# A change to a kernel

A Trainium2 kernel in Tile. Each change is traced through the code before it is run; then its result is given, and at the end why.

## The inputs

From the reference program:

~~~python
kernel_name = 'mk_gnn_preln_d1_gnn_r8_57709c'
_drawn_inputs = setup_inputs
def setup_inputs(seed: int=0):
    np.random.seed(seed)
    _w = jnp.asarray
    def _rec_inputs():
        import jax
        import jax.numpy as jnp
        _gk = jax.random.key(seed)
        x = -0.0003713 + 1 * jax.random.normal(jax.random.fold_in(_gk, 1), (12500, 128), jnp.float32)
        src = jax.random.randint(jax.random.fold_in(_gk, 2), (200000,), 0, 12500, jnp.int32)
        dst = jax.random.randint(jax.random.fold_in(_gk, 3), (200000,), 0, 12500, jnp.int32)
        _o = jnp.argsort(dst, stable=True)
        src = src[_o]
        dst = dst[_o]
        return (x, src, dst)
    x, src, dst = _rec_inputs()
    def _L0_gnn_setup():
        import jax, jax.numpy as jnp
        import numpy as np
        N, E, D, H = (12500, 75000, 128, 512)
        key = jax.random.key(seed)
        ks = jax.random.split(key, 9)
        s = 0.05
        return {'z': jax.random.normal(ks[0], (N, D), dtype=jnp.float32), 'edge_index': jax.random.randint(ks[1], (2, E), 0, N, dtype=jnp.int64), 'Wg': jax.random.normal(ks[2], (D, D), dtype=jnp.float32) * s, 'Ws': jax.random.normal(ks[3], (D, D), dtype=jnp.float32) * s, 'bg': jnp.zeros((D,), dtype=jnp.float32), 'W1': jax.random.normal(ks[4], (D, H), dtype=jnp.float32) * s, 'b1': jnp.zeros((H,), dtype=jnp.float32), 'W2': jax.random.normal(ks[5], (H, H), dtype=jnp.float32) * s, 'b2': jnp.zeros((H,), dtype=jnp.float32), 'W3': jax.random.normal(ks[6], (H, D), dtype=jnp.float32) * s, 'b3': jnp.zeros((D,), dtype=jnp.float32)}
    _L0_gnn_all = _L0_gnn_setup()
    _L0_gnn_in = {k: v for k, v in _L0_gnn_all.items() if k in ('Wg', 'Ws', 'bg', 'W1', 'b1', 'W2', 'b2', 'W3', 'b3')}
    del _L0_gnn_all
    return {'x': x, 'src': src, 'dst': dst, 'L0_gnn_Wg': _L0_gnn_in['Wg'], 'L0_gnn_Ws': _L0_gnn_in['Ws'], 'L0_gnn_bg': _L0_gnn_in['bg'], 'L0_gnn_W1': _L0_gnn_in['W1'], 'L0_gnn_b1': _L0_gnn_in['b1'], 'L0_gnn_W2': _L0_gnn_in['W2'], 'L0_gnn_b2': _L0_gnn_in['b2'], 'L0_gnn_W3': _L0_gnn_in['W3'], 'L0_gnn_b3': _L0_gnn_in['b3']}
def setup_inputs(seed=0):
    import zlib
    import numpy as np
    out = dict(_drawn_inputs(seed))
    spreads = {'L0_gnn_bg': (0.0, 0.1),
     'L0_gnn_b1': (0.0, 0.1),
     'L0_gnn_b2': (0.0, 0.1),
     'L0_gnn_b3': (0.0, 0.1)}
    factors = {}
    for name, (base, spread) in spreads.items():
        noise = np.random.default_rng([zlib.crc32(name.encode()), seed]).standard_normal(out[name].shape)
        drawn = base * np.exp(spread * noise) if base else spread * noise
        out[name] = jnp.asarray(drawn.astype(out[name].dtype))
    for name, factor in factors.items():
        out[name] = (out[name] * factor).astype(out[name].dtype)
    return out
~~~

## The kernel

This version passes the check below.

~~~python
from contextlib import ExitStack
import concourse.bass as bass
import concourse.tile as tile
from concourse import mybir
from concourse._compat import with_exitstack
F32 = mybir.dt.float32
BF16 = mybir.dt.bfloat16
I32 = mybir.dt.int32
U8 = mybir.dt.uint8
AF = mybir.ActivationFunctionType
ALU = mybir.AluOpType
AX = mybir.AxisListType
PSUM = bass.MemoryType.PSUM
P = 128
EPS = 1e-5
CPR = 16
BLK = 512
PIECE = 14
GRP = 8
NRAW = 10
RAW0 = 256
STEP = 40
AHEAD = 48
SLOW0 = 160
EACH = 72
TOGETHER = 4
LOADS = 32
LATE = 12
LEAD = 16
QUICK = 1376
WINDOWS = ((0, 144), (1496, 88), (1536, 56), (1552, 40))
W_RAW = 160
W_MAX = max(W_RAW, *(w for _, w in WINDOWS))
NCOPY = 4
GPIECE = 16
GAHEAD = 3
def windowed(ctx, tc, x, src, dst, Wg, Ws, bg, W1, b1, W2, b2, W3, b3, out, flag):
    nc = tc.nc
    N, D = x.shape
    (E,) = src.shape
    H = W1.shape[1]
    HM = H // P
    NT = -(-N // P)
    NP = NT * P
    ROW = CPR * P
    NROW = -(-E // ROW)
    FULL = E // ROW
    REST = E - FULL * ROW
    NCH = -(-E // P)
    LAST = E - (NCH - 1) * P
    NCOL = NROW * CPR
    RAW1 = RAW0 + NRAW * STEP
    per = N * P // E
    assert D == P and H % P == 0 and per * E == N * P and RAW0 % GRP == STEP % GRP == 0
    assert all(c % GRP == 0 for c, _ in WINDOWS) and RAW1 <= WINDOWS[1][0]
    def raw(c):
        return RAW0 <= c < RAW1 and (c - RAW0) % STEP < GRP
    slow, n = [], 0
    for c in range(SLOW0, NCH - 12):
        if raw(c):
            continue
        if n <= 0:
            slow.append(c)
            n = EACH
        else:
            n -= 1
    def first(w, span=per):
        return (span - w) // 2
    def window(c):
        if raw(c):
            return per * (c - c % GRP) + first(W_RAW, per * GRP), W_RAW
        w = [w for c0, w in WINDOWS if c0 <= c][-1]
        return per * c + first(w), w
    blocks, n = [], 0
    for w in [BLK] * (N // BLK - 1) + [BLK // 2] + [P] * 2 + [P - 16]:
        blocks.append((n, w))
        n += w
    blocks.append((n, N - n))
    assert 0 < N - n <= P
    dram = ctx.enter_context(tc.tile_pool(name="dram", bufs=1, space=bass.MemoryType.DRAM))
    const = ctx.enter_context(tc.tile_pool(name="const", bufs=1))
    raws = ctx.enter_context(tc.tile_pool(name="raws", bufs=1))
    rows_one = ctx.enter_context(tc.tile_pool(name="rows_one", bufs=4))
    rows_in = ctx.enter_context(tc.tile_pool(name="rows_in", bufs=AHEAD))
    ps_c = ctx.enter_context(tc.tile_pool(name="ps_c", bufs=1, space=PSUM))
    ps_a = ctx.enter_context(tc.tile_pool(name="ps_a", bufs=2, space=PSUM))
    ps_m = ctx.enter_context(tc.tile_pool(name="ps_m", bufs=3, space=PSUM))
    ps_b = ctx.enter_context(tc.tile_pool(name="ps_b", bufs=1, space=PSUM))
    ps_t = ctx.enter_context(tc.tile_pool(name="ps_t", bufs=1, space=PSUM))
    rsrc = const.tile([P, NRAW, GRP], I32, name="rsrc")
    rdst = const.tile([P, NRAW, GRP], I32, name="rdst")
    for t, a in ((rsrc, src), (rdst, dst)):
        a = a[RAW0 * P : RAW1 * P].rearrange("(u e) -> u e", u=NRAW)[:, : GRP * P]
        for u0, u1 in ((0, 1), (1, NRAW)):
            nc.sync.dma_start(t[:, u0:u1], a[u0:u1].rearrange("u (p k) -> p u k", p=P))
    jp = const.tile([P, P], I32, name="jp")
    nc.gpsimd.iota(jp, pattern=[[1, P]], base=0, channel_multiplier=-1)
    lane_i = const.tile([P, W_MAX], I32, name="lane_i")
    nc.gpsimd.iota(lane_i, pattern=[[1, W_MAX]], base=0, channel_multiplier=0)
    row_i = const.tile([P, NROW], I32, name="row_i")
    nc.gpsimd.iota(row_i, pattern=[[per * CPR, NROW]], base=0, channel_multiplier=0)
    q_i = const.tile([P, CPR], I32, name="q_i")
    nc.gpsimd.iota(q_i, pattern=[[per, CPR]], base=first(WINDOWS[0][1]), channel_multiplier=0)
    raw_rows = []
    for g in range(NRAW):
        t = raws.tile([P, GRP, D], F32, name=f"raw{g}")
        for j in range(GRP):
            nc.gpsimd.indirect_dma_start(
                out=t[:, j, :], out_offset=None, in_=x,
                in_offset=bass.IndirectOffsetOnAxis(ap=rsrc[:, g, j : j + 1], axis=0),
            )
        raw_rows.append(t)
    ident = const.tile([P, P], F32, name="ident")
    nc.vector.tensor_scalar(ident, jp, 0.0, None, op0=ALU.is_equal)
    ones = const.tile([P, P], BF16, name="ones")
    nc.vector.memset(ones, 1.0)
    eps = const.tile([P, 1], F32, name="eps")
    nc.vector.memset(eps, EPS)
    shared = ps_c.tile([P, BLK], F32, name="shared")
    lane, row_f = shared[:, :W_MAX], shared[:, W_MAX : W_MAX + NROW]
    stats_raw = shared[:, BLK - 2 * NRAW * GRP :].rearrange("p (s c) -> p s c", s=2)
    assert W_MAX + NROW + 2 * NRAW * GRP <= BLK
    nc.vector.tensor_copy(lane, lane_i)
    htab = dram.tile([NP, D], F32, name="htab")
    scol = const.tile([P, NCOL], I32, name="scol")
    dloc = const.tile([P, NCOL], F32, name="dloc")
    def spread(f, k):
        return f[:, :, None].to_broadcast([P, k, D])
    def centre(pool, xt, k, stats, bufs=2):
        nc.vector.tensor_reduce(stats[:, 0], xt, AX.X, ALU.add)
        nc.vector.scalar_tensor_tensor(xt, spread(stats[:, 0], k), -1.0 / D, xt, op0=ALU.mult, op1=ALU.add)
        sq = pool.tile([P, k, D], F32, name=f"sq{k}", bufs=bufs)
        nc.scalar.activation(sq, xt, AF.Square)
        nc.vector.tensor_reduce(stats[:, 1], sq, AX.X, ALU.add)
    def factors(stats):
        nc.scalar.activation(stats[:, 1], stats[:, 1], AF.Sqrt, bias=eps, scale=1.0 / D)
        nc.vector.reciprocal(stats[:, 1], stats[:, 1])
    def scale(h, xt, k, stats):
        nc.vector.scalar_tensor_tensor(h, xt, 0.0, spread(stats[:, 1], k), op0=ALU.max, op1=ALU.mult)
    with tc.tile_pool(name="setup", bufs=1) as sp, tc.tile_pool(name="ln", bufs=2) as ln:
        def indices(name, a, pad, keep):
            r = sp.tile([NROW, ROW], I32, name="idx_raw")
            nc.vector.memset(r, pad)
            even = FULL // 16 * 16
            for s0, s1 in ((0, even), (even, FULL)):
                if s1 > s0:
                    nc.scalar.dma_start(r[s0:s1, :], a[s0 * ROW : s1 * ROW].rearrange("(p e) -> p e", e=ROW))
            nc.scalar.dma_start(r[FULL : FULL + 1, :REST], a[FULL * ROW : E].rearrange("(p e) -> p e", p=1))
            rf = sp.tile([NROW, ROW], F32, name="idx_f")
            nc.vector.tensor_copy(rf, r)
            for q0 in range(0, CPR, 4):
                p = ps_m.tile([P, 4, P], F32, name="pm")
                for q in range(4):
                    nc.tensor.transpose(p[:, q, :NROW], rf[:, (q0 + q) * P : (q0 + q + 1) * P], ident[:NROW, :NROW])
                keep(q0, p[:, :, :NROW].rearrange("p q r -> p r q"))
        def by_row(t):
            return t.rearrange("p (r q) -> p r q", q=CPR)
        def keep_src(q0, p):
            nc.vector.tensor_copy(by_row(scol)[:, :, q0 : q0 + 4], p)
        def keep_dst(q0, p):
            nc.vector.tensor_tensor(
                by_row(dloc)[:, :, q0 : q0 + 4], p, by_row(low)[:, :, q0 : q0 + 4], op=ALU.subtract
            )
        pieces = [(0, 4), (4, PIECE - 4)] + [(t, min(PIECE, NT - t)) for t in range(PIECE, NT, PIECE)]
        for i, (t0, k) in enumerate(pieces):
            xt = ln.tile([P, PIECE, D], F32, name="xt", bufs=3)
            whole = min(N - t0 * P, k * P) // P
            rest = min(N - t0 * P, k * P) - whole * P
            if rest:
                nc.vector.memset(xt[:, whole, :], 0.0)
            nc.sync.dma_start(xt[:, :whole, :], x[t0 * P : (t0 + whole) * P, :].rearrange("(t p) d -> p t d", p=P))
            if rest:
                nc.sync.dma_start(xt[:rest, whole, :], x[(t0 + whole) * P : N, :])
            if i == 1:
                indices("src", src, 0, keep_src)
            stats = ps_a.tile([P, BLK], F32, name="agg")[:, : 2 * k].rearrange("p (s t) -> p s t", s=2)
            xt = xt[:, :k]
            centre(ln, xt, k, stats)
            factors(stats)
            h = ln.tile([P, PIECE, D], F32, name="h")
            scale(h[:, :k], xt, k, stats)
            nc.sync.dma_start(htab[t0 * P : (t0 + k) * P, :].rearrange("(t p) d -> p t d", p=P), h[:, :k])
        low = sp.tile([P, NCOL], F32, name="low")
        nc.vector.tensor_copy(row_f, row_i)
        nc.vector.tensor_tensor(
            by_row(low), row_f[:, :, None].to_broadcast([P, NROW, CPR]), q_i[:, None, :].to_broadcast([P, NROW, CPR]),
            op=ALU.add,
        )
        for c0, w in WINDOWS[1:]:
            v = low[:, c0:]
            nc.vector.tensor_scalar(v, v, float(first(w) - window(c0 - 1)[0] + per * (c0 - 1)), None, op0=ALU.add)
        indices("dst", dst, 2 * N, keep_dst)
        steps, at = (t[:, RAW0:RAW1].rearrange("p (u k) -> p u k", k=STEP) for t in (dloc, low))
        nc.vector.scalar_tensor_tensor(
            steps[:, :, :GRP], rdst, float(first(WINDOWS[0][1]) - first(W_RAW, per * GRP)),
            at[:, :, :1].to_broadcast([P, NRAW, GRP]), op0=ALU.add, op1=ALU.subtract,
        )
    wg = const.tile([P, D], F32, name="wg")
    nc.scalar.dma_start(wg, Wg)
    ws = const.tile([P, D], F32, name="ws")
    nc.scalar.dma_start(ws, Ws)
    w1 = const.tile([P, H], F32, name="w1")
    nc.scalar.dma_start(w1, W1)
    w2 = const.tile([P, HM, H], F32, name="w2")
    nc.scalar.dma_start(w2, W2.rearrange("(k p) f -> p k f", p=P))
    w3 = const.tile([P, HM, D], F32, name="w3")
    nc.scalar.dma_start(w3, W3.rearrange("(k p) f -> p k f", p=P))
    bgc = const.tile([P, 1], F32, name="bgc")
    nc.scalar.dma_start(bgc, bg.rearrange("(p o) -> p o", o=1))
    b1c = const.tile([P, HM], F32, name="b1c")
    b2c = const.tile([P, HM], F32, name="b2c")
    for m in range(HM):
        nc.scalar.dma_start(b1c[:, m : m + 1], b1[m * P : (m + 1) * P].rearrange("(p o) -> p o", o=1))
        nc.scalar.dma_start(b2c[:, m : m + 1], b2[m * P : (m + 1) * P].rearrange("(p o) -> p o", o=1))
    b3c = const.tile([P, 1], F32, name="b3c")
    nc.scalar.dma_start(b3c, b3.rearrange("(p o) -> p o", o=1))
    total = const.tile([1, len(blocks)], F32, name="total")
    ed = ctx.enter_context(tc.tile_pool(name="ed", bufs=3))
    ml = ctx.enter_context(tc.tile_pool(name="ml", bufs=2))
    rows_t, ohs, acc = {}, {}, {}
    class pe:
        def matmul(*a, **k):
            tc.keep_in_program_order(nc.tensor.matmul(*a, **k))
        def transpose(*a, **k):
            tc.keep_in_program_order(nc.tensor.transpose(*a, **k))
    def flat(t):
        return t.rearrange("p a b -> p (a b)")
    def sp_dma(*a):
        tc.keep_in_program_order(nc.sync.dma_start(*a))
    def gather(c):
        r = rows_in.tile([P, D], F32, name="rows")
        nc.gpsimd.indirect_dma_start(
            out=r, out_offset=None, in_=htab,
            in_offset=bass.IndirectOffsetOnAxis(ap=scol[:, c : c + 1], axis=0),
        )
        rows_t[c] = r
    ROWB = 4 * D
    hbytes = htab.rearrange("n d -> (n d)").bitcast(U8)
    at_i = const.tile([len(slow), P], I32, name="at_i")
    for i, c in enumerate(slow):
        nc.scalar.dma_start(at_i[i : i + 1, :], src[c * P : (c + 1) * P].rearrange("(o p) -> o p", o=1))
    place = const.tile([len(slow), P], I32, name="place")
    nc.vector.tensor_scalar(place, at_i, float(ROWB), None, op0=ALU.mult)
    class act:
        def activation(*a, **k):
            tc.keep_in_program_order(nc.scalar.activation(*a, **k))
        def copy(*a):
            tc.keep_in_program_order(nc.scalar.copy(*a))
    def row_loads():
        for i, c in enumerate(slow):
            r = rows_one.tile([P, D], F32, name="srows")
            rows_t[c] = r
            rb = r.bitcast(U8)
            for p0 in range(0, P, LOADS):
                loads, vs = nc.values_load_multi_w_load_instructions(
                    place[i : i + 1, p0 : p0 + LOADS], engines=[mybir.EngineType.SP], min_val=0,
                    max_val=(N - 1) * ROWB,
                    skip_runtime_bounds_check_because="src holds rows of x, as the indirect DMAs take it to",
                )
                for ld in loads:
                    tc.keep_in_program_order(ld)
                for p, v in enumerate(vs, p0):
                    sp_dma(rb[p : p + 1, :], hbytes[bass.ds(v, ROWB)].rearrange("(o b) -> o b", o=1))
                    if (p + 1) % TOGETHER == 0:
                        yield
    def raw_stats(i):
        return stats_raw[:, :, i * GRP : (i + 1) * GRP]
    def raw_scaled(i):
        h = raw_rows[i]
        scale(h, h, GRP, raw_stats(i))
        for j in range(GRP):
            rows_t[RAW0 + i * STEP + j] = h[:, j]
    OHS = 4
    PITCH = WINDOWS[0][1] + per * (GRP - 1)
    oh_bufs = [const.tile([P, GRP, PITCH], F32, name=f"oh{i}") for i in range(OHS)]
    oh_w = [WINDOWS[0][1]] * OHS
    for t in oh_bufs:
        nc.vector.memset(t, 0.0)
    counts = {}
    def onehot(g):
        k = min(GRP, NCH - g * GRP)
        lo, w = window(g * GRP)
        is_raw = raw(g * GRP)
        oh = ed.tile([P, GRP, W_RAW], F32, name="ohr", bufs=2) if is_raw else oh_bufs[g % OHS]
        if not is_raw and w < oh_w[g % OHS]:
            nc.vector.memset(oh[:, :, w : oh_w[g % OHS]], 0.0)
            oh_w[g % OHS] = w
        nc.vector.tensor_tensor(
            oh[:, :k, :w], lane[:, None, :w].to_broadcast([P, k, w]),
            dloc[:, g * GRP : g * GRP + k][:, :, None].to_broadcast([P, k, w]), op=ALU.is_equal,
        )
        ohs[g] = oh
        step, n = (oh.shape[2], w) if is_raw else (PITCH - per, w + per * (k - 1))
        cnt = ed.tile([P, PITCH], BF16, name="cnt", bufs=16)
        part, row, col = oh.ap
        shifted = bass.AP(tensor=oh.tensor, offset=oh.offset, ap=[part, [col[0], n], [step * col[0], k]])
        with nc.allow_low_precision(reason="whole numbers up to the chunks of a group"):
            nc.vector.tensor_reduce(cnt[:, :n], shifted, AX.X, ALU.add)
        counts[g] = (lo, n, cnt)
    reach = [[] for _ in blocks]
    for c in range(NCH):
        lo, w = window(c)
        for b, (n, m) in enumerate(blocks):
            if lo < n + m and lo + w > n:
                reach[b].append(c)
    rds = {}
    def count(b):
        n, m = blocks[b]
        dg = flat(ps_m.tile([P, 4, P], F32, name="pm"))
        groups = sorted({c // GRP for c in reach[b]})
        for g in groups:
            lo, w, cnt = counts[g]
            a0, a1 = max(lo, n), min(lo + w, n + m)
            pe.matmul(
                dg[:, a0 - n : a1 - n], ones, cnt[:, a0 - lo : a1 - lo], start=(g == groups[0]), stop=(g == groups[-1]),
                skip_group_check=True,
            )
        rd = ml.tile([P, BLK], F32, name="rd", bufs=3)
        nc.vector.tensor_scalar(rd[:, :m], dg[:, :m], 1.0, None, op0=ALU.max)
        nc.vector.tensor_reduce(total[:, b : b + 1], dg[:1, :m], AX.X, ALU.add)
        nc.vector.reciprocal(rd[:, :m], rd[:, :m])
        rds[b] = rd
    across = [[c for c in reach[b] if c in reach[b + 1]] for b in range(len(blocks) - 1)] + [[]]
    inside = [[c for c in cs if c not in across[b] and (b == 0 or c not in across[b - 1])] for b, cs in enumerate(reach)]
    assert all(sum(c in cs for cs in across + inside) == 1 for c in range(NCH))
    edge = {}
    def edge_span(b):
        spans = [window(c) for c in across[b]]
        return min(lo for lo, _ in spans), max(lo + w for lo, w in spans)
    def add(c):
        rows, oh = rows_t.pop(c), ohs[c // GRP][:, c % GRP]
        lo, w = window(c)
        b = min(b for b, cs in enumerate(reach) if c in cs)
        n, m = blocks[b]
        if c in across[b]:
            e0, e1 = edge_span(b)
            if c == across[b][0]:
                edge[b] = ps_b.tile([P, BLK], F32, name="edge")
            pe.matmul(
                edge[b][:, lo - e0 : lo - e0 + w], rows, oh[:, :w], start=(c == across[b][0]),
                stop=(c == across[b][-1]), skip_group_check=True,
            )
            if c == across[b][-1]:
                sums = ed.tile([P, BLK], F32, name="sums", bufs=2)
                act.copy(sums[:, : e1 - e0], edge.pop(b)[:, : e1 - e0])
                edges[b] = sums
            return
        a0, a1 = max(lo, n), min(lo + w, n + m)
        if b not in acc:
            acc[b] = ps_a.tile([P, BLK], F32, name="agg")
            start = True
        else:
            start = False
        pe.matmul(
            acc[b][:, a0 - n : a1 - n], rows, oh[:, a0 - lo : a1 - lo], start=start,
            stop=(c == inside[b][-1] and not across[b]), skip_group_check=True,
        )
    edges = {}
    def merge(b):
        e0, e1 = edge_span(b)
        sums = edges.pop(b)
        for i in (b, b + 1):
            n, m = blocks[i]
            a0, a1 = max(e0, n), min(e1, n + m)
            new = i not in acc
            if new:
                acc[i] = ps_a.tile([P, BLK], F32, name="agg")
            pe.matmul(
                acc[i][:, a0 - n : a1 - n], ident, sums[:, a0 - e0 : a1 - e0], start=new, stop=(i == b),
                skip_group_check=True,
            )
    owns, hTs, xss, stores = {}, {}, {}, []
    def own(s):
        n0 = s * BLK
        n = min(BLK, N - n0)
        k = -(-n // P)
        hb = ml.tile([P, BLK // P, D], F32, name="hb", bufs=2)
        sp_dma(hb[:, :k], htab[n0 : n0 + k * P, :].rearrange("(t p) d -> p t d", p=P))
        owns[s] = hb
    def own_turned(s):
        k = -(-min(BLK, N - s * BLK) // P)
        hb = owns.pop(s)
        pt = ps_t.tile([P, BLK // P, P], F32, name="pt")
        for t in range(k):
            pe.transpose(pt[:, t, :], hb[:, t, :], ident)
        hT = ml.tile([P, BLK], F32, name="hT")
        act.copy(hT[:, : k * P], pt[:, :k, :].rearrange("p t n -> p (t n)"))
        hTs[s] = hT
    def own_part(b):
        n0, n = blocks[b]
        whole = n // P
        if n == BLK:
            xb = ml.tile([P, BLK // P, D], F32, name="xb")
        else:
            xb = ml.tile([P, -(-n // P), D], F32, name=f"xs{b}", bufs=1)
        if whole:
            sp_dma(xb[:, :whole, :], x[n0 : n0 + whole * P, :].rearrange("(t p) d -> p t d", p=P))
        if n > whole * P:
            sp_dma(xb[: n - whole * P, whole, :], x[n0 + whole * P : n0 + n, :])
        xss[b] = xb
    h0s, h1s, h2s, h3s = {}, {}, {}, {}
    def costs(b):
        n = blocks[b][1]
        return n, 4 * (n / 2400 + 0.003), 0.5 + n / 1200
    def wide(b):
        return (P, 2) if blocks[b][1] <= P else (BLK, 1)
    def part0(b):
        n, mm, hop = costs(b)
        s, off = divmod(blocks[b][0], BLK)
        if n == BLK:
            own_part(b)
        yield 0, 0
        mT = ml.tile([P, BLK], F32, name="mT")
        nc.vector.tensor_tensor(mT[:, :n], acc[b][:, :n], rds.pop(b)[:, :n], op=ALU.mult)
        yield mm, 0
        p0 = flat(ps_m.tile([P, 4, P], F32, name="pm"))
        pe.matmul(p0[:, :n], ws, hTs[s][:, off : off + n], start=True, stop=False)
        yield mm, n / 90
        pe.matmul(p0[:, :n], wg, mT[:, :n], start=False, stop=True)
        h0s[b] = ml.tile([P, BLK], F32, name="h0")
        act.activation(h0s[b][:, :n], p0[:, :n], AF.Relu, bias=bgc)
    def part1(b, spread):
        n, mm, hop = costs(b)
        size, bufs = wide(b)
        h0, h1s[b] = h0s.pop(b), ml.tile([P, HM, size], F32, name=f"h1_{size}", bufs=bufs)
        for m in range(HM):
            if spread and m > 1:
                yield 0, 0
            yield mm, hop if m == 0 else 0
            p1 = flat(ps_m.tile([P, 4, P], F32, name="pm"))
            pe.matmul(p1[:, :n], w1[:, m * P : (m + 1) * P], h0[:, :n], start=True, stop=True)
            act.activation(h1s[b][:, m, :n], p1[:, :n], AF.Tanh, bias=b1c[:, m : m + 1])
    def part2(b):
        n, mm, hop = costs(b)
        size, bufs = wide(b)
        h1, h2s[b] = h1s.pop(b), ml.tile([P, HM, size], F32, name=f"h2_{size}", bufs=bufs)
        for m in range(HM):
            p2 = flat(ps_m.tile([P, 4, P], F32, name="pm"))
            for kk in range(HM):
                yield mm, hop if m == 0 and kk == HM - 1 else 0
                pe.matmul(
                    p2[:, :n], w2[:, kk, m * P : (m + 1) * P], h1[:, kk, :n], start=(kk == 0), stop=(kk == HM - 1)
                )
            act.activation(h2s[b][:, m, :n], p2[:, :n], AF.Tanh, bias=b2c[:, m : m + 1])
    def part3(b):
        n, mm, hop = costs(b)
        h2 = h2s.pop(b)
        p3 = flat(ps_m.tile([P, 4, P], F32, name="pm"))
        for kk in range(HM):
            yield mm, hop if kk == HM - 1 else 0
            pe.matmul(p3[:, :n], w3[:, kk, :], h2[:, kk, :n], start=(kk == 0), stop=(kk == HM - 1))
        h3s[b] = ml.tile([P, BLK], F32, name="h3", bufs=1)
        act.activation(h3s[b][:, :n], p3[:, :n], AF.Identity, bias=b3c)
    def part4(b):
        n0, (n, mm, hop) = blocks[b][0], costs(b)
        k, whole = -(-n // P), n // P
        rest = n - whole * P
        xb, h3 = xss.pop(b), h3s.pop(b)
        yield k * 0.225, hop
        po = ps_t.tile([P, BLK // P, P], F32, name="pt")
        for t in range(k):
            r = min(P, n - t * P)
            pe.transpose(po[:r, t, :], h3[:, t * P : t * P + r], ident)
        o = ml.tile([P, BLK // P, D], F32, name="o")
        if whole:
            nc.vector.tensor_tensor(o[:, :whole], po[:, :whole], xb[:, :whole], op=ALU.add)
            stores.append((at, out[n0 : n0 + whole * P, :].rearrange("(t p) d -> p t d", p=P), o[:, :whole, :]))
        if rest:
            nc.vector.tensor_tensor(o[:rest, whole], po[:rest, whole], xb[:rest, whole], op=ALU.add)
            stores.append((at, out[n0 + whole * P : n0 + n, :], o[:rest, whole, :]))
    def one_by_one(*parts):
        for part in parts:
            yield from part()
    def layers(b, before):
        part = lambda f, *a: lambda: f(*a)
        last = [] if before is None else [part(part3, before), part(part4, before)]
        if reach[b][-1] + LEAD < QUICK:
            return one_by_one(
                part(part0, b), *last[:1], part(part1, b, True), *last[1:], part(part2, b)
            )
        return one_by_one(
            *last, part(part0, b), part(part1, b, False), part(part2, b), part(part3, b), part(part4, b)
        )
    order = [c for c in range(NCH) if not raw(c) and c not in slow]
    loading = row_loads()
    work, done, nxt, behind = [], 0, 0, 0
    ngrp = -(-NCH // GRP)
    span = BLK // per
    now = at = 0
    def store(upto):
        while stores and stores[0][0] <= upto:
            sp_dma(*stores.pop(0)[1:])
    def soonest():
        two = work[: 2 if len(work) > 1 and work[1][3] < work[0][3] and work[0][4] else 1]
        return min(two, key=lambda w: max(w[2], now), default=None)
    def go_on(w):
        nonlocal now
        if w:
            now = max(now, w[2]) + w[1]
            w[1:4] = *next(w[0], (None, 0)), w[3] + 1
            w[2] += now
            if w[1] is None:
                work.remove(w)
    own(0)
    own(1)
    own_turned(0)
    onehot(0)
    onehot(1)
    counted = 0
    for c in range(NCH):
        g = c // GRP
        at = c
        store(c if c >= QUICK else c - LATE)
        if c % GRP == 0 and g + 2 < ngrp:
            onehot(g + 2)
            if raw((g + 2) * GRP):
                raw_scaled(((g + 2) * GRP - RAW0) // STEP)
            if 2 <= g < 2 + NRAW:
                centre(ed, raw_rows[g - 2], GRP, raw_stats(g - 2), bufs=1)
            if g == 2 + NRAW:
                factors(stats_raw)
        while c % GRP == GRP // 2 and counted < len(blocks) and reach[counted][-1] // GRP <= g + (c >= QUICK):
            count(counted)
            counted += 1
        while nxt < len(order) and nxt < behind + AHEAD:
            gather(order[nxt])
            nxt += 1
        if not raw(c) and c not in slow:
            behind += 1
            batch = behind * P // (EACH * TOGETHER)
            if behind > SLOW0 - 3 * EACH and batch > (behind - 1) * P // (EACH * TOGETHER):
                next(loading, 0)
        if c >= QUICK:
            there = 7.5 + 1.251 * (NRAW * GRP + order.index(c)) if c not in slow else 0
            while soonest() and max(now, soonest()[2]) < there:
                go_on(soonest())
            now = max(now, there) + 0.27
        add(c)
        lead = LEAD if c < QUICK else 2
        if done < len(blocks) and (c - lead if across[done] else c) >= reach[done][-1]:
            if across[done]:
                merge(done)
            quick = reach[done][-1] + LEAD >= QUICK
            before = done - 1 if done and reach[done - 1][-1] + LEAD < QUICK else None
            work.append([layers(done, before), 0, 0, 0, quick and blocks[done][1] <= P])
            done += 1
        if c % span == span - 10 and (c // span + 1) * BLK < N:
            own_turned(c // span + 1)
            if (c // span + 2) * BLK < N:
                own(c // span + 2)
        if c < QUICK:
            if c % 2 == 0:
                go_on(work[0] if work else None)
        if c == QUICK:
            for b, (_, n) in enumerate(blocks):
                if n < BLK:
                    own_part(b)
    while soonest():
        go_on(soonest())
        store(NCH)
    seen = const.tile([1, 1], F32, name="seen")
    nc.vector.tensor_reduce(seen, total, AX.X, ALU.add)
    nc.vector.tensor_scalar(flag, seen, float(E), None, op0=ALU.not_equal)
def general(ctx, tc, x, src, dst, Wg, Ws, bg, W1, b1, W2, b2, W3, b3, out):
    nc = tc.nc
    N, D = x.shape
    (E,) = src.shape
    H = W1.shape[1]
    HM = H // P
    assert D == P and H % P == 0
    NT = -(-N // P)
    NP = NT * P
    TAIL = N - (NT - 1) * P
    NR = NP + P
    ROW = CPR * P
    NROW = -(-E // ROW)
    FULL = E // ROW
    REST = E - FULL * ROW
    NGROUP = -(-E // (NCOPY * P))
    assert NROW <= P and NT <= P and TAIL < P and REST
    dram = ctx.enter_context(tc.tile_pool(name="g_dram", bufs=1, space=bass.MemoryType.DRAM))
    const = ctx.enter_context(tc.tile_pool(name="g_const", bufs=1))
    keep = ctx.enter_context(tc.tile_pool(name="g_keep", bufs=1))
    htab = dram.tile([NP, D], F32, name="htab")
    agg = [dram.tile([NR, D], F32, name=f"agg{j}") for j in range(NCOPY)]
    jp = const.tile([P, P], I32, name="jp")
    nc.gpsimd.iota(jp, pattern=[[1, P]], base=0, channel_multiplier=-1)
    ident = const.tile([P, P], F32, name="ident")
    nc.vector.tensor_scalar(ident, jp, 0.0, None, op0=ALU.is_equal)
    before = const.tile([P, P], F32, name="before")
    nc.vector.tensor_scalar(before, jp, 0.0, None, op0=ALU.is_lt)
    lane_i = const.tile([P, P], I32, name="lane_i")
    nc.gpsimd.iota(lane_i, pattern=[[1, P]], base=0, channel_multiplier=0)
    lane = const.tile([P, P], BF16, name="lane")
    nc.vector.tensor_copy(lane, lane_i)
    spare_i = const.tile([P, 1], I32, name="spare_i")
    nc.gpsimd.iota(spare_i, pattern=[[1, 1]], base=NP, channel_multiplier=1)
    spare = const.tile([P, 1], F32, name="spare")
    nc.vector.tensor_copy(spare, spare_i)
    eps = const.tile([P, 1], F32, name="eps")
    nc.vector.memset(eps, EPS)
    pieces = [(t, min(GPIECE, NT - t)) for t in range(0, NT, GPIECE)]
    xs = []
    for i, (t0, nt) in enumerate(pieces):
        xt = keep.tile([P, nt, D], F32, name=f"x{i}")
        rows = min(N - t0 * P, nt * P)
        whole = rows // P
        if rows < nt * P:
            nc.vector.memset(xt[:, whole, :], 0.0)
        nc.sync.dma_start(xt[:, :whole, :], x[t0 * P : (t0 + whole) * P, :].rearrange("(t p) d -> p t d", p=P))
        if rows < nt * P:
            nc.sync.dma_start(xt[:TAIL, whole, :], x[(t0 + whole) * P : N, :])
        xs.append(xt)
    cols_pool = tc.tile_pool(name="g_cols", bufs=1)
    cols = cols_pool.__enter__()
    setup = tc.tile_pool(name="g_setup", bufs=1)
    sp = setup.__enter__()
    raw = {}
    for name, a, pad in (("src", src, 0), ("dst", dst, N)):
        r = sp.tile([NROW, ROW], I32, name=f"{name}_raw")
        nc.vector.memset(r, pad)
        even = FULL // 16 * 16
        for lo, hi in ((0, even), (even, FULL)):
            if hi > lo:
                nc.scalar.dma_start(r[lo:hi, :], a[lo * ROW : hi * ROW].rearrange("(p e) -> p e", e=ROW))
        nc.scalar.dma_start(r[FULL : FULL + 1, :REST], a[FULL * ROW : E].rearrange("(p e) -> p e", p=1))
        raw[name] = r
    wg = const.tile([P, D], F32, name="wg")
    nc.scalar.dma_start(wg, Wg)
    ws = const.tile([P, D], F32, name="ws")
    nc.scalar.dma_start(ws, Ws)
    w1 = const.tile([P, H], F32, name="w1")
    nc.scalar.dma_start(w1, W1)
    w2 = const.tile([P, HM, H], F32, name="w2")
    nc.scalar.dma_start(w2, W2.rearrange("(k p) f -> p k f", p=P))
    w3 = const.tile([P, HM, D], F32, name="w3")
    nc.scalar.dma_start(w3, W3.rearrange("(k p) f -> p k f", p=P))
    bgc = const.tile([P, 1], F32, name="bgc")
    nc.scalar.dma_start(bgc, bg.rearrange("(p o) -> p o", o=1))
    b1c = const.tile([P, HM], F32, name="b1c")
    b2c = const.tile([P, HM], F32, name="b2c")
    for m in range(HM):
        nc.scalar.dma_start(b1c[:, m : m + 1], b1[m * P : (m + 1) * P].rearrange("(p o) -> p o", o=1))
        nc.scalar.dma_start(b2c[:, m : m + 1], b2[m * P : (m + 1) * P].rearrange("(p o) -> p o", o=1))
    b3r = const.tile([P, D], F32, name="b3r")
    nc.scalar.dma_start(b3r, bass.AP(tensor=b3.tensor, offset=b3.offset, ap=[[0, P], [1, D]]))
    ZC = NR * D // P // 9
    zero = sp.tile([P, ZC], F32, name="zero")
    nc.gpsimd.memset(zero, 0.0)
    for j in range(NCOPY):
        flat = agg[j].rearrange("(p r) d -> p (r d)", p=P)
        nc.sync.dma_start(
            flat.rearrange("p (i c) -> p i c", c=ZC), zero[:, None, :].to_broadcast([P, 9, ZC])
        )
    NCOL = NROW * CPR
    dcol = cols.tile([P, NROW, CPR], F32, name="dcol")
    scol = cols.tile([P, NROW, CPR], I32, name="scol")
    ps_tr = tc.tile_pool(name="g_ps_tr", bufs=2, space=PSUM)
    pst = ps_tr.__enter__()
    for name, col in (("src", scol), ("dst", dcol)):
        rf = sp.tile([NROW, ROW], F32, name=f"{name}_f", tag="rf")
        nc.vector.tensor_copy(rf, raw[name])
        for q0 in range(0, CPR, 4):
            p = pst.tile([P, 4, P], F32, name="tr")
            for q in range(4):
                nc.tensor.transpose(p[:, q, :NROW], rf[:, (q0 + q) * P : (q0 + q + 1) * P], ident[:NROW, :NROW])
            nc.vector.tensor_copy(col[:, :, q0 : q0 + 4], p[:, :, :NROW].rearrange("p q r -> p r q"))
    dcol = dcol.rearrange("p r q -> p (r q)")
    scol = scol.rearrange("p r q -> p (r q)")
    to_spare = cols.tile([P, NCOL], F32, name="to_spare")
    nc.vector.tensor_scalar(to_spare, dcol, -1.0, spare, op0=ALU.mult, op1=ALU.add)
    dint = sp.tile([P, NCOL], I32, name="dint")
    nc.vector.tensor_copy(dint, dcol)
    part = sp.tile([P, NCOL], I32, name="part")
    nc.vector.tensor_scalar(part, dint, P - 1, None, op0=ALU.bitwise_and)
    dlow = cols.tile([P, NCOL], BF16, name="dlow")
    nc.vector.tensor_copy(dlow, part)
    part2 = sp.tile([P, NCOL], I32, name="part2", tag="part")
    nc.vector.tensor_scalar(part2, dint, 7, None, op0=ALU.logical_shift_right)
    dhigh = cols.tile([P, NCOL], BF16, name="dhigh")
    nc.vector.tensor_copy(dhigh, part2)
    hT = []
    with tc.tile_pool(name="g_ln", bufs=2) as ln:
        for i, (t0, nt) in enumerate(pieces):
            st = ln.tile([P, GPIECE, 6], F32, name="st")
            mv = ln.tile([P, GPIECE, 2], F32, name="mv")
            for t in range(nt):
                nc.vector.bn_stats(st[:, t, :], xs[i][:, t, :])
                nc.vector.bn_aggr(mv[:, t, :], st[:, t, :])
            rstd = ln.tile([P, GPIECE], F32, name="rstd")
            shift = ln.tile([P, GPIECE], F32, name="shift")
            nc.scalar.activation(rstd[:, :nt], mv[:, :nt, 1], AF.Sqrt, bias=eps)
            nc.vector.reciprocal(rstd[:, :nt], rstd[:, :nt])
            nc.vector.scalar_tensor_tensor(
                shift[:, :nt], mv[:, :nt, 0], -1.0, rstd[:, :nt], op0=ALU.mult, op1=ALU.mult
            )
            h = ln.tile([P, GPIECE, D], F32, name="h")
            for t in range(nt):
                nc.scalar.activation(
                    h[:, t, :], xs[i][:, t, :], AF.Relu, bias=shift[:, t : t + 1], scale=rstd[:, t : t + 1]
                )
            nc.sync.dma_start(htab[t0 * P : (t0 + nt) * P, :].rearrange("(t p) d -> p t d", p=P), h[:, :nt, :])
            ht = keep.tile([P, nt * P], F32, name=f"hT{i}")
            for a in range(0, nt, 4):
                k = min(4, nt - a)
                p = pst.tile([P, 4, P], F32, name="tr")
                for t in range(k):
                    nc.tensor.transpose(p[:, t, :], h[:, a + t, :], ident)
                nc.vector.tensor_copy(ht[:, a * P : (a + k) * P], p[:, :k, :].rearrange("p t n -> p (t n)"))
            hT.append(ht)
            nc.vector.tensor_tensor(
                xs[i], xs[i], b3r[:, None, :].to_broadcast([P, nt, D]), op=ALU.add
            )
    ps_tr.__exit__(None, None, None)
    setup.__exit__(None, None, None)
    rdeg = keep.tile([P, NT], F32, name="rdeg")
    G = NCOPY
    with (
        tc.tile_pool(name="g_ed", bufs=2) as ed,
        tc.tile_pool(name="g_ed_in", bufs=GAHEAD + 1) as ed_in,
        tc.tile_pool(name="g_ps_b", bufs=2, space=PSUM) as ps_b,
        tc.tile_pool(name="g_ps_s", bufs=2, space=PSUM) as ps_s,
        tc.tile_pool(name="g_ps_d", bufs=1, space=PSUM) as ps_d,
    ):
        deg = ps_d.tile([P, NT], F32, name="deg")
        def gather(g):
            rows = ed_in.tile([P, G, D], F32, name="rows")
            for j in range(G):
                c = g * G + j
                nc.gpsimd.indirect_dma_start(
                    out=rows[:, j, :], out_offset=None, in_=htab,
                    in_offset=bass.IndirectOffsetOnAxis(ap=scol[:, c : c + 1], axis=0),
                )
            return rows
        def add(g, rows):
            cs = slice(g * G, (g + 1) * G)
            across = ps_b.tile([P, G, P], F32, name="across")
            for j in range(G):
                c = g * G + j
                nc.tensor.transpose(across[:, j, :], dcol[:, c : c + 1].to_broadcast([P, P]), ident)
            same = ed.tile([P, G, P], F32, name="same")
            nc.vector.tensor_tensor(
                same, across, dcol[:, cs][:, :, None].to_broadcast([P, G, P]), op=ALU.is_equal
            )
            dup = ed.tile([P, G, P], F32, name="dup")
            nc.vector.tensor_tensor(dup, same, before[:, None, :].to_broadcast([P, G, P]), op=ALU.mult)
            cnt = ed.tile([P, G], F32, name="cnt")
            nc.vector.tensor_reduce(cnt, dup, AX.X, ALU.add)
            off = ed.tile([P, G], F32, name="off")
            nc.vector.scalar_tensor_tensor(off, cnt, 0.0, to_spare[:, cs], op0=ALU.is_gt, op1=ALU.mult)
            idx = ed.tile([P, G], I32, name="idx", bufs=4)
            nc.vector.tensor_tensor(idx, off, dcol[:, cs], op=ALU.add)
            sums = ps_s.tile([P, G, D], F32, name="sums")
            for j in range(G):
                nc.tensor.matmul(sums[:, j, :], same[:, j, :], rows[:, j, :], start=True, stop=True)
            sums_sb = ed.tile([P, G, D], F32, name="sums_sb", bufs=4)
            nc.scalar.copy(sums_sb, sums)
            for j in range(G):
                nc.gpsimd.indirect_dma_start(
                    out=agg[j], out_offset=bass.IndirectOffsetOnAxis(ap=idx[:, j : j + 1], axis=0),
                    in_=sums_sb[:, j, :], in_offset=None, compute_op=ALU.add,
                )
            low = ed.tile([P, G, P], BF16, name="low")
            nc.vector.tensor_tensor(
                low, dlow[:, cs][:, :, None].to_broadcast([P, G, P]),
                lane[:, None, :].to_broadcast([P, G, P]), op=ALU.is_equal,
            )
            high = ed.tile([P, G, NT], BF16, name="high")
            nc.vector.tensor_tensor(
                high, dhigh[:, cs][:, :, None].to_broadcast([P, G, NT]),
                lane[:, None, :NT].to_broadcast([P, G, NT]), op=ALU.is_equal,
            )
            for j in range(G):
                nc.tensor.matmul(
                    deg, low[:, j, :], high[:, j, :],
                    start=(g == 0 and j == 0), stop=(g == NGROUP - 1 and j == G - 1),
                )
        ahead = [gather(g) for g in range(min(GAHEAD, NGROUP))]
        for g in range(NGROUP):
            if g + GAHEAD < NGROUP:
                ahead.append(gather(g + GAHEAD))
            add(g, ahead.pop(0))
        nc.vector.tensor_scalar(rdeg, deg, 1.0, None, op0=ALU.max)
        nc.vector.reciprocal(rdeg, rdeg)
    cols_pool.__exit__(None, None, None)
    with (
        tc.tile_pool(name="g_ml_in", bufs=3) as ml_in,
        tc.tile_pool(name="g_ml", bufs=2) as ml,
        tc.tile_pool(name="g_ps_t", bufs=2, space=PSUM) as ps_t,
        tc.tile_pool(name="g_ps_m", bufs=4, space=PSUM) as ps_m,
        tc.tile_pool(name="g_ps_o", bufs=2, space=PSUM) as ps_o,
    ):
        for t0 in range(0, NT, 4):
            k = min(4, NT - t0)
            n = k * P
            i, a = divmod(t0, GPIECE)
            parts = ml_in.tile([P, NCOPY, 4, D], F32, name="parts")
            for j in range(NCOPY):
                q = nc.sync if j % 2 == 0 else nc.scalar
                q.dma_start(
                    parts[:, j, :k, :], agg[j][t0 * P : (t0 + k) * P, :].rearrange("(t p) d -> p t d", p=P)
                )
            mean = ml.tile([P, 4, D], F32, name="mean")
            nc.vector.tensor_tensor(mean[:, :k], parts[:, 0, :k], parts[:, 1, :k], op=ALU.add)
            other = ml.tile([P, 4, D], F32, name="other")
            nc.vector.tensor_tensor(other[:, :k], parts[:, 2, :k], parts[:, 3, :k], op=ALU.add)
            nc.vector.tensor_tensor(mean[:, :k], mean[:, :k], other[:, :k], op=ALU.add)
            nc.vector.tensor_tensor(
                mean[:, :k], mean[:, :k], rdeg[:, t0 : t0 + k][:, :, None].to_broadcast([P, k, D]), op=ALU.mult
            )
            pt = ps_t.tile([P, 4, P], F32, name="pt")
            for t in range(k):
                nc.tensor.transpose(pt[:, t, :], mean[:, t, :], ident)
            mT = ml.tile([P, 4 * P], F32, name="mT")
            nc.vector.tensor_copy(mT[:, :n], pt[:, :k, :].rearrange("p t n -> p (t n)"))
            p0 = ps_m.tile([P, 4 * P], F32, name="pm")
            nc.tensor.matmul(p0[:, :n], ws, hT[i][:, a * P : a * P + n], start=True, stop=False)
            nc.tensor.matmul(p0[:, :n], wg, mT[:, :n], start=False, stop=True)
            h0 = ml.tile([P, 4 * P], F32, name="h0")
            nc.scalar.activation(h0[:, :n], p0[:, :n], AF.Relu, bias=bgc)
            h1 = ml.tile([P, HM, 4 * P], F32, name="h1")
            for m in range(HM):
                p1 = ps_m.tile([P, 4 * P], F32, name="pm")
                nc.tensor.matmul(p1[:, :n], w1[:, m * P : (m + 1) * P], h0[:, :n], start=True, stop=True)
                nc.scalar.activation(h1[:, m, :n], p1[:, :n], AF.Tanh, bias=b1c[:, m : m + 1])
            h2 = ml.tile([P, HM, 4 * P], F32, name="h2")
            for m in range(HM):
                p2 = ps_m.tile([P, 4 * P], F32, name="pm")
                for kk in range(HM):
                    nc.tensor.matmul(
                        p2[:, :n], w2[:, kk, m * P : (m + 1) * P], h1[:, kk, :n],
                        start=(kk == 0), stop=(kk == HM - 1),
                    )
                nc.scalar.activation(h2[:, m, :n], p2[:, :n], AF.Tanh, bias=b2c[:, m : m + 1])
            po = ps_o.tile([P, 4, D], F32, name="po")
            for t in range(k):
                for kk in range(HM):
                    nc.tensor.matmul(
                        po[:, t, :], h2[:, kk, t * P : (t + 1) * P], w3[:, kk, :],
                        start=(kk == 0), stop=(kk == HM - 1),
                    )
            o = ml.tile([P, 4, D], F32, name="o")
            nc.vector.tensor_tensor(o[:, :k], po[:, :k], xs[i][:, a : a + k, :], op=ALU.add)
            whole = min(k, (N - t0 * P) // P)
            nc.sync.dma_start(
                out[t0 * P : (t0 + whole) * P, :].rearrange("(t p) d -> p t d", p=P), o[:, :whole, :]
            )
            if whole < k:
                nc.sync.dma_start(out[(t0 + whole) * P : N, :], o[:TAIL, whole, :])
@with_exitstack
def gnn_kernel(ctx: ExitStack, tc: tile.TileContext, *args):
    nc = tc.nc
    keep = ctx.enter_context(tc.tile_pool(name="flags", bufs=1))
    flag = keep.tile([1, 1], I32, name="flag")
    with ExitStack() as inner:
        windowed(inner, tc, *args, flag)
    outside = nc.values_load(flag, min_val=0, max_val=P)
    with tc.If(outside > 0):
        with ExitStack() as inner:
            general(inner, tc, *args)
_INS = [
    "x", "src", "dst", "L0_gnn_Wg", "L0_gnn_Ws", "L0_gnn_bg", "L0_gnn_W1", "L0_gnn_b1",
    "L0_gnn_W2", "L0_gnn_b2", "L0_gnn_W3", "L0_gnn_b3",
]
_OUTS = [((12500, 128), "float32")]
def kernel(**inputs):
    import numpy as _np
    import concourse.bacc as _bacc
    import concourse.tile as _tile
    from concourse import mybir as _mybir
    from concourse.bass_utils import run_bass_kernel_spmd as _run
    nc = _bacc.Bacc("TRN2", target_bir_lowering=False, num_devices=1)
    arrays, args = {}, []
    for name in _INS:
        a = _np.ascontiguousarray(inputs[name])
        arrays[f"in_{name}_dram"] = a
        args.append(nc.dram_tensor(f"in_{name}_dram", a.shape, _mybir.dt.from_np(a.dtype), kind="ExternalInput").ap())
    for i, (shape, dtype) in enumerate(_OUTS):
        dt = _mybir.dt.from_np(_np.dtype(dtype))
        args.append(nc.dram_tensor(f"out_{i}_dram", shape, dt, kind="ExternalOutput").ap())
    with _tile.TileContext(nc) as tc:
        gnn_kernel(tc, *args)
    r = _run(nc, [arrays], core_ids=[0])
    got = tuple(r.results[0][f"out_{i}_dram"] for i in range(len(_OUTS)))
    return got[0]
~~~

## The check

Each version is built for the chip and then run in the instruction-level simulator with its race detector on. The run must end, and the outputs must be finite and agree with the reference within bounds. A version can fail by a data race, a semaphore race, a deadlock, NaN or inf, wrong values, a read of memory that it has not written, or a refusal by the build. The simulator fills memory that was never written with NaN and refuses most reads of bytes that still belong to an earlier tile. Tile gives a tile its slot at its first write; tiles of one tag take their slots in the order in which the code first writes them, while other ready work may be reordered; a deadlock over slots is found when the kernel is built.

## Change 1, to the kernel above

~~~diff
--- before.py
+++ after.py
@@ -20,14 +20,14 @@
 NRAW = 10
 RAW0 = 256
 STEP = 40
-AHEAD = 48
+AHEAD = 44
 SLOW0 = 160
 EACH = 72
 TOGETHER = 4
 LOADS = 32
 LATE = 12
 LEAD = 16
-QUICK = 1376
+QUICK = 1312
 WINDOWS = ((0, 144), (1496, 88), (1536, 56), (1552, 40))
 W_RAW = 160
 W_MAX = max(W_RAW, *(w for _, w in WINDOWS))
@@ -130,7 +130,10 @@
         nc.vector.tensor_reduce(stats[:, 0], xt, AX.X, ALU.add)
         nc.vector.scalar_tensor_tensor(xt, spread(stats[:, 0], k), -1.0 / D, xt, op0=ALU.mult, op1=ALU.add)
         sq = pool.tile([P, k, D], F32, name=f"sq{k}", bufs=bufs)
-        nc.scalar.activation(sq, xt, AF.Square)
+        if bufs > 1:
+            nc.scalar.activation(sq, xt, AF.Square)
+        else:
+            nc.vector.tensor_tensor(sq, xt, xt, op=ALU.mult)
         nc.vector.tensor_reduce(stats[:, 1], sq, AX.X, ALU.add)
     def factors(stats):
         nc.scalar.activation(stats[:, 1], stats[:, 1], AF.Sqrt, bias=eps, scale=1.0 / D)
@@ -383,7 +386,7 @@
         pt = ps_t.tile([P, BLK // P, P], F32, name="pt")
         for t in range(k):
             pe.transpose(pt[:, t, :], hb[:, t, :], ident)
-        hT = ml.tile([P, BLK], F32, name="hT")
+        hT = ml.tile([P, BLK], F32, name="hT", bufs=3)
         act.copy(hT[:, : k * P], pt[:, :k, :].rearrange("p t n -> p (t n)"))
         hTs[s] = hT
     def own_part(b):
@@ -398,25 +401,25 @@
         if n > whole * P:
             sp_dma(xb[: n - whole * P, whole, :], x[n0 + whole * P : n0 + n, :])
         xss[b] = xb
-    h0s, h1s, h2s, h3s = {}, {}, {}, {}
+    mTs, h0s, h1s, h2s, h3s = {}, {}, {}, {}, {}
     def costs(b):
         n = blocks[b][1]
         return n, 4 * (n / 2400 + 0.003), 0.5 + n / 1200
     def wide(b):
         return (P, 2) if blocks[b][1] <= P else (BLK, 1)
+    def mean(b):
+        n, mm, hop = costs(b)
+        yield 0, 0
+        mTs[b] = ml.tile([P, BLK], F32, name="mT")
+        nc.vector.tensor_tensor(mTs[b][:, :n], acc[b][:, :n], rds.pop(b)[:, :n], op=ALU.mult)
     def part0(b):
         n, mm, hop = costs(b)
         s, off = divmod(blocks[b][0], BLK)
-        if n == BLK:
-            own_part(b)
-        yield 0, 0
-        mT = ml.tile([P, BLK], F32, name="mT")
-        nc.vector.tensor_tensor(mT[:, :n], acc[b][:, :n], rds.pop(b)[:, :n], op=ALU.mult)
         yield mm, 0
         p0 = flat(ps_m.tile([P, 4, P], F32, name="pm"))
         pe.matmul(p0[:, :n], ws, hTs[s][:, off : off + n], start=True, stop=False)
         yield mm, n / 90
-        pe.matmul(p0[:, :n], wg, mT[:, :n], start=False, stop=True)
+        pe.matmul(p0[:, :n], wg, mTs.pop(b)[:, :n], start=False, stop=True)
         h0s[b] = ml.tile([P, BLK], F32, name="h0")
         act.activation(h0s[b][:, :n], p0[:, :n], AF.Relu, bias=bgc)
     def part1(b, spread):
@@ -433,6 +436,8 @@
     def part2(b):
         n, mm, hop = costs(b)
         size, bufs = wide(b)
+        if n == BLK:
+            own_part(b)
         h1, h2s[b] = h1s.pop(b), ml.tile([P, HM, size], F32, name=f"h2_{size}", bufs=bufs)
         for m in range(HM):
             p2 = flat(ps_m.tile([P, 4, P], F32, name="pm"))
@@ -471,15 +476,17 @@
     def one_by_one(*parts):
         for part in parts:
             yield from part()
-    def layers(b, before):
+    def layers(b, prev, older):
         part = lambda f, *a: lambda: f(*a)
-        last = [] if before is None else [part(part3, before), part(part4, before)]
+        of = lambda block, *parts: [] if block is None else [part(f, block) for f in parts]
         if reach[b][-1] + LEAD < QUICK:
             return one_by_one(
-                part(part0, b), *last[:1], part(part1, b, True), *last[1:], part(part2, b)
+                part(mean, b), *of(older, part3), part(part0, b), *of(prev, part2), *of(older, part4),
+                part(part1, b, True),
             )
         return one_by_one(
-            *last, part(part0, b), part(part1, b, False), part(part2, b), part(part3, b), part(part4, b)
+            *of(older, part3), *of(prev, part2), *of(older, part4), *of(prev, part3, part4),
+            part(mean, b), part(part0, b), part(part1, b, False), *of(b, part2, part3, part4),
         )
     order = [c for c in range(NCH) if not raw(c) and c not in slow]
     loading = row_loads()
@@ -541,10 +548,11 @@
             if across[done]:
                 merge(done)
             quick = reach[done][-1] + LEAD >= QUICK
-            before = done - 1 if done and reach[done - 1][-1] + LEAD < QUICK else None
-            work.append([layers(done, before), 0, 0, 0, quick and blocks[done][1] <= P])
+            prev, older = (i if i >= 0 and reach[i][-1] + LEAD < QUICK else None for i in (done - 1, done - 2))
+            older = None if quick and prev is None else older
+            work.append([layers(done, prev, older), 0, 0, 0, quick and blocks[done][1] <= P])
             done += 1
-        if c % span == span - 10 and (c // span + 1) * BLK < N:
+        if c % span == span // 2 and (c // span + 1) * BLK < N:
             own_turned(c // span + 1)
             if (c // span + 2) * BLK < N:
                 own(c // span + 2)
~~~

### Trace

1. The diff, hunk by hunk.
 - `AHEAD` 48→44: bufs of tag `rows`, and the gather bound. `QUICK` 1376→1312: the switch from paced to timed issue.
 - `centre`: with `bufs=1` (raw groups, tile `sq8`) the square moves from `nc.scalar` to `nc.vector.tensor_tensor`.
 - `hT`: bufs 2→3.
 - `mTs` dict and new `mean(b)`, taken out of `part0`; `own_part(b)` for 512-wide blocks moves into `part2`.
 - `layers(b, prev, older)`: parts of three blocks in one sequence.
 - `work.append`: computes `prev` and `older`.
 - `own_turned`/`own`: moved from c%64==54 to c%64==32.

2. Constants. per = 12500·128/200000 = 8, NCH = 1563, span = 64. There are 28 blocks: 0–22 are 512 wide, 23 is 256, 24 and 25 are 128, 26 is 112, 27 is 100. A 144-wide window starts at 8c−68, so `reach[b][-1]` = 64(b+1)+8 for most blocks; a raw group makes block 6 end at 455. The test `reach + 16 < 1312` holds up to b=19 (1288+16=1304); block 20 (1352) is the first quick one.

3. `rows`. `nxt < behind + AHEAD` still matches `bufs=AHEAD`: gather(behind+43) takes the slot of row behind−1, whose matmul was emitted in an earlier iteration. Space: −4·512 bytes for `rows`, +2048 for the third `hT`; net zero per partition.

4. Square on VectorE. `nc.vector.tensor_tensor(sq, xt, xt, op=ALU.mult)` has fp32 SBUF operands, all starting at partition 0, shape [P,8,D] on each. `xt` is written just before by `scalar_tensor_tensor` and `sq` is read just after by `tensor_reduce`. The Trainium skill's VectorE page says the drain alone does not protect a same-engine read after write; these are tile accesses, and Tile emits those waits. Setup calls have bufs=2 and keep Square. Closed.

5. Do the paced steps fit a span? Yields for a middle block: mean 1, part3 4, part0 2, part2 16, part4 1, part1 4+2. That is 30, so 31 `go_on` calls. Block b is appended at c=64(b+1)+24 and one call comes each even c, so 32 calls before the next append. Block 19: appended at 1304, four calls by 1310. At 1312 `there` is about 1630 while `now` holds only summed costs of about 600, so the while loop finishes block 19 at once. Work is strictly sequential, since `work[0][4]` is False.

6. Does every block get all parts once? Block 0: `i >= 0` fails for −1 and −2, giving None, None. Middle: layers(b) runs mean, part0, part1 of b, part2 of b−1, part3 and part4 of b−2. layers(19) finishes 17 and runs part2(18). Block 20: prev=19, older=18; it runs part3(18), part2(19), part4(18), part3(19), part4(19), then all of 20. Block 21: prev is None because 20 is quick; older would be 19, but `older = None if quick and prev is None` removes the repeat. `hs` dictionaries are popped once each.

7. Are single-buffered tags reused too early?
 - `h1_512` (1): part2(b−1) reads in layers(b) before part1(b) writes.
 - `h2_512` (1): part3(b−2) precedes part2(b−1) in both branches.
 - `h3` (1): part3(18), part4(18), part3(19), part4(19) keep write and read paired.
 In each, the last reader is emitted before the next writer, so the ordered PE and ACT queues meet no wait on a later instruction.

8. `xb` (2 bufs). `own_part(b−1)` at the start of part2 comes while xb[b−2] waits for part4(b−2), later in the same sequence. Two live tiles, two slots; xb[b−3] was read by part4 in layers(b−1). In the transition: part4(17) at c=1312, own_part(19), part4(18), part4(19), own_part(20). The SP queue can hold behind only an already emitted reader. Small blocks load at `c == QUICK`, with their own tags.

9. `hT` (3 bufs). part0(b) reads hT[b] on the seventh call, near c=64(b+1)+36. own_turned(b+2) is at 64(b+1)+32, just before. Live: b, b+1, b+2, exactly three; hT[b+2] takes the slot of hT[b−1], read a span earlier. Late trips: own_turned(22) at 1376 takes the slot of 19, read at 1312; own_turned(23) at 1440 takes 20's, and own_turned(24) at 1504 takes 21's. By the cost figures part0(20) falls near c=1390 and part0(21) near 1425. `hb` (2): own(s+2) follows own_turned(s+1), and slot s was turned a span before.

10. PSUM `agg` (2 banks). Could acc[b+2] meet an unread acc[b]? Paced: mean(b) is the second call, c=64(b+1)+26, while acc[b+2] starts at 64(b+2)+9. Block 20 puts mean behind about 30 µs of older parts, so it appears near c=1385; acc[22] first appears at add(1417). Even a late mean depends only on earlier PE work and `rds`. In the tail, block 24 is appended at 1526 and acc[26] starts at 1539, with the same independence. Bank conflicts: Tile orders accesses within a bank.

11. `rds[b]` exists before mean: count(b) at c=64(b+1)+12 against +26; for block 20, g=168 with the `c >= QUICK` bonus gives c=1348, before 1354. `mTs[b]` is written by mean and popped by part0(b), two calls apart at most; tag `mT` has two slots, and at most two generators interleave among the narrow last blocks, in the same call sequence as when mean sat inside part0.

12. `pm` (3) and `pt` (1). A generator holds one `pm` across yields; two interleaved ones plus count make three. `pt` is filled and emptied in one emission by own_turned or part4, so no yield splits it. `o` (2): part4(17) at 1312 is stored at 1313, before part4(19) needs that slot.

13. Weighing. No step left a missing write, a repeated part, or a slot whose reader is emitted behind its next writer. The riskiest access is hT[b+2]'s copy four chunks before part0(b) reads hT[b]; `name="hT", bufs=3` closes it. The likeliest remaining danger is a slot cycle around the 1312 transition, which the emission order of steps 6–10 speaks against. The forecast is a pass.

Verdict before the run: it passes the check (chance of passing: 90 in 100).

### Result

The version passed the check. It also gave the right result on a Trainium2 chip.

## Why change 1 passed

A near version deadlocked:

~~~text
DeadlockException: Deadlock detected!
Tile hT_16790 (needed by I-16791, InstTensorCopy from kernel.py::251) is waiting for a slot of tag 'hT' (without tag= or offset=, a tile's tag is its name) of pool 'ml' (bufs=2); all of that tag's slots are held by hT_15191, hT_15988.
[cut]
~~~

From that version to this one:

~~~diff
--- before.py
+++ after.py
@@ -21,5 +21,5 @@
 RAW0 = 256
 STEP = 40
-AHEAD = 48
+AHEAD = 44
 SLOW0 = 160
 EACH = 72
@@ -387,5 +387,5 @@
         for t in range(k):
             pe.transpose(pt[:, t, :], hb[:, t, :], ident)
-        hT = ml.tile([P, BLK], F32, name="hT")
+        hT = ml.tile([P, BLK], F32, name="hT", bufs=3)
         act.copy(hT[:, : k * P], pt[:, :k, :].rearrange("p t n -> p (t n)"))
         hTs[s] = hT
~~~

The tight place is `hT`. The change calls `own_turned` at `c % span == span // 2` and puts `*of(older, part3)` ahead of `part(part0, b)`.

For a middle block b, `own_turned(b+2)` is emitted at c=64(b+1)+32. `part0(b)` emits its read of `hTs[s]` on the seventh `go_on`, at 64(b+1)+36. So in emission order hT[b], hT[b+1] and hT[b+2] are all written before hT[b] is read; for b=20 parts of block 19 likely stand between the copy at 1376 and that read.

`bufs=3` gives the third slot: hT[b+2] takes hT[b−1]'s, whose last read was emitted about a span earlier. The extra 2048 bytes per partition equal the four 512-byte `rows` slots that `AHEAD = 44` gives up.

The near version keeps two slots. Its message names that state: `hT_16790` waits for a slot of tag `'hT'` with `(bufs=2)`, both held, by `hT_15191` and `hT_15988`. Likely these are hT[b+2], hT[b] and hT[b+1].

The copy is emitted before the matmul that would free the slot, and `act.copy` and `pe.matmul` both go through `tc.keep_in_program_order`. That this ordering closes the cycle across the two engines is likely; its definition is not printed.

The deciding rule, from the code and the message: in a pinned instruction order, where the oldest tile's last reader comes behind work that needs instructions emitted after the waiting write, a tag needs as many slots as tiles written before that reader is emitted.

The trace in hindsight. The forecast was right. Step 9 likely decided it with its late trips: `own_turned(22)` at 1376, `part0(20)` near c=1390, three live tiles against three slots. The near version's message confirms that two are too few. One statement in step 11 is false: `mTs[b]` is not popped "two calls apart at most". In a middle block `*of(older, part3)` stands between `mean` and `part0`, so `mTs[b]` is written on the second call and popped on the eighth, six calls apart. This does no harm, since paced work is strictly sequential and the next block's `mean` comes about a span later. Step 7 followed only the wide blocks; `h3` under the interleaving of the narrow last blocks was left unexamined, and the pass settles that it builds without a slot cycle. The places of `part0(20)` and `part0(21)` in step 9 are estimates from the cost figures. The result settles the doubt of step 13 about a slot cycle around the 1312 transition, and the chip run was also right.

To carry over. When a change moves a tile's writer earlier or its reader later in a pinned instruction order, recount the tiles of that tag written before the oldest one's last reader is emitted, and compare the count with `bufs`.
